# Top-k threshold search in the adjacency phase: bitwise bisection replaced by repeated eight-wide max and match-replace, with the tie count and masking sequence rewritten around it

A Trainium2 kernel in raw Bass, reviewed for correctness before it was run.

## The reference

~~~python
import numpy as np
import jax
import jax.numpy as jnp
def _softmax(x, axis=-1):
    return jax.nn.softmax(x, axis=axis)
def _gelu(x):
    return jax.nn.gelu(x, approximate=True)
def _silu(x):
    return jax.nn.silu(x)
def _sigmoid(x):
    return jax.nn.sigmoid(x)
def _layernorm(x, axis=-1, eps=1e-5):
    m = jnp.mean(x, axis=axis, keepdims=True)
    v = jnp.var(x, axis=axis, keepdims=True)
    return (x - m) / jnp.sqrt(v + eps)
def _scatter_add(tgt, idx, src, axis=0):
    return tgt.at[idx].add(src)
def _segment_sum(src, seg, n):
    return jax.ops.segment_sum(src, seg, n)
kernel_name = 'mk_conv_seq_d1_conv_nhwc64_3acdc1'
def setup_inputs(seed: int = 0):
    np.random.seed(seed)
    _w = jnp.asarray
    def _rec_inputs():
        import jax
        import jax.numpy as jnp
        _gk = jax.random.key(seed)
        x = -0.000125 + 0.9999 * jax.random.normal(jax.random.fold_in(_gk, 1), (8, 128, 512, 64), jnp.float32)
        return x
    x = _rec_inputs()
    def _L0_conv_setup():
        import jax, jax.numpy as jnp
        import numpy as np
        B, C, N, T = (8, 128, 512, 64)
        key = jax.random.key(seed)
        ks = jax.random.split(key, 16)
        s = 0.05
        return {'x': jax.random.normal(ks[0], (B, C, N, T), jnp.float32), 'W_w': jax.random.normal(ks[1], (C, C), jnp.float32) * s, 'W_b': jax.random.normal(ks[2], (C,), jnp.float32) * s, 'conv_w': jax.random.normal(ks[3], (C, C), jnp.float32) * s, 'conv_b': jax.random.normal(ks[4], (C,), jnp.float32) * s, 'theta': jax.random.normal(ks[5], (C, C), jnp.float32) * s, 'memory': jax.random.normal(ks[6], (N, C), jnp.float32) * s, 'a_vec': jax.random.uniform(ks[7], (2 * C, 1), jnp.float32) * s, 'cw': jax.random.normal(ks[8], (N, N), jnp.float32) * s, 'cwa': jax.random.normal(ks[9], (N, N), jnp.float32) * s, 'fc_w': jax.random.normal(ks[10], (1, 2), jnp.float32) * s, 'fc_b': jax.random.normal(ks[11], (1,), jnp.float32) * s, 'emb': jax.random.normal(ks[12], (1, C, N, 1), jnp.float32), 'cheb': jax.random.normal(ks[13], (1, N, N), jnp.float32)}
    _L0_conv_all = _L0_conv_setup()
    _L0_conv_in = {k: v for k, v in _L0_conv_all.items() if k in ('W_w', 'W_b', 'conv_w', 'conv_b', 'theta', 'memory', 'a_vec', 'cw', 'cwa', 'fc_w', 'fc_b', 'emb', 'cheb', )}
    del _L0_conv_all
    return {
        "x": x,
        "L0_conv_W_w": _L0_conv_in["W_w"],
        "L0_conv_W_b": _L0_conv_in["W_b"],
        "L0_conv_conv_w": _L0_conv_in["conv_w"],
        "L0_conv_conv_b": _L0_conv_in["conv_b"],
        "L0_conv_theta": _L0_conv_in["theta"],
        "L0_conv_memory": _L0_conv_in["memory"],
        "L0_conv_a_vec": _L0_conv_in["a_vec"],
        "L0_conv_cw": _L0_conv_in["cw"],
        "L0_conv_cwa": _L0_conv_in["cwa"],
        "L0_conv_fc_w": _L0_conv_in["fc_w"],
        "L0_conv_fc_b": _L0_conv_in["fc_b"],
        "L0_conv_emb": _L0_conv_in["emb"],
        "L0_conv_cheb": _L0_conv_in["cheb"],
    }
def reference(x, L0_conv_W_w, L0_conv_W_b, L0_conv_conv_w, L0_conv_conv_b, L0_conv_theta, L0_conv_memory, L0_conv_a_vec, L0_conv_cw, L0_conv_cwa, L0_conv_fc_w, L0_conv_fc_b, L0_conv_emb, L0_conv_cheb):
    import jax
    import jax.numpy as jnp
    def _L0_conv_ref(x, W_w, W_b, conv_w, conv_b, theta, memory, a_vec, cw, cwa, fc_w, fc_b, emb, cheb):
        import jax, jax.numpy as jnp
        import numpy as np
        B, C, N, T = (8, 128, 512, 64)
        c = x.shape[1]
        skip = x
        xw = jnp.einsum('bcnt,dc->bdnt', x, W_w) + W_b[None, :, None, None]
        x_in = jnp.transpose(xw, (0, 3, 2, 1))
        h = x_in.sum(axis=1)
        Wh1 = h @ a_vec[:c]
        Wh2 = h @ a_vec[c:]
        e = Wh1 + jnp.transpose(Wh2, (0, 2, 1))
        adj_w = e * cw
        scale = 1.0 / jnp.sqrt(jnp.asarray(c, x.dtype))
        adj1 = jax.nn.softmax(jax.nn.relu(jnp.einsum('btnc,mc->bnm', x_in, memory) * scale), axis=-1)
        adj2 = jax.nn.softmax(jax.nn.relu(jnp.einsum('bnc,bmc->bnm', h, h) * scale), axis=-1)
        adj_f = jnp.stack([adj1, adj2], axis=-1) @ fc_w[0] + fc_b[0]
        adj_w = adj_w + adj_f * cwa
        adj_w = jax.nn.softmax(adj_w, axis=-1)
        n = adj_w.shape[-1]
        k = int(n * 0.8)
        _, idx = jax.lax.top_k(adj_w, k)
        bi = jnp.arange(adj_w.shape[0])[:, None, None]
        ni = jnp.arange(n)[None, :, None]
        mask = jnp.zeros_like(adj_w).at[bi, ni, idx].set(1.0)
        adj = adj_w * mask
        xh = jnp.einsum('bcnt,bnm->bcmt', xw, adj)
        xh = jnp.einsum('bcnt,cd->bdnt', xh, theta)
        out = jnp.einsum('bcnt,dc->bdnt', xh, conv_w) + conv_b[None, :, None, None]
        return out * emb + skip
    def _gn(v, G=32, eps=1e-5):
        B_, H_, W_, C_ = v.shape
        g = v.reshape(B_, H_, W_, G, C_ // G)
        m = jnp.mean(g, axis=(1, 2, 4), keepdims=True)
        s = jnp.var(g, axis=(1, 2, 4), keepdims=True)
        return ((g - m) / jnp.sqrt(s + eps)).reshape(v.shape)
    def _ln_c(v, eps=1e-6):
        m = jnp.mean(v, axis=-1, keepdims=True)
        s = jnp.var(v, axis=-1, keepdims=True)
        return (v - m) / jnp.sqrt(s + eps)
    def _ln_t(v, eps=1e-5):
        m = jnp.mean(v, axis=-1, keepdims=True)
        s = jnp.var(v, axis=-1, keepdims=True)
        return (v - m) / jnp.sqrt(s + eps)
    def _to_tokens(v):
        B_, H_, W_, C_ = v.shape
        return v.reshape(B_, H_ * W_, C_)
    def _from_tokens(t, like):
        return t.reshape(like.shape)
    x = _L0_conv_ref(x, L0_conv_W_w, L0_conv_W_b, L0_conv_conv_w, L0_conv_conv_b, L0_conv_theta, L0_conv_memory, L0_conv_a_vec, L0_conv_cw, L0_conv_cwa, L0_conv_fc_w, L0_conv_fc_b, L0_conv_emb, L0_conv_cheb)
    return x
_drawn_inputs = setup_inputs
def setup_inputs(seed=0):
    import zlib
    import numpy as np
    out = dict(_drawn_inputs(seed))
    spreads = {}
    factors = {'L0_conv_W_w': 7.439,
     'L0_conv_W_b': 4.09,
     'L0_conv_conv_w': 3.678,
     'L0_conv_theta': 3.4,
     'L0_conv_memory': 200.0,
     'L0_conv_a_vec': 8.0,
     'L0_conv_cw': 8.0,
     'L0_conv_cwa': 200.0,
     'L0_conv_fc_w': 200.0,
     'L0_conv_conv_b': 8.0}
    for name, (base, spread) in spreads.items():
        noise = np.random.default_rng([zlib.crc32(name.encode()), seed]).standard_normal(out[name].shape)
        drawn = base * np.exp(spread * noise) if base else spread * noise
        out[name] = jnp.asarray(drawn.astype(out[name].dtype))
    for name, factor in factors.items():
        out[name] = (out[name] * factor).astype(out[name].dtype)
    return out
~~~

## The kernel before

This version passed the check below.

~~~python
from contextlib import ExitStack
import numpy as np
import concourse.bass as bass
from concourse import mybir
F32 = mybir.dt.float32
F32R = mybir.dt.float32r
I32 = mybir.dt.int32
ALU = mybir.AluOpType
ACT = mybir.ActivationFunctionType
AX = mybir.AxisListType
B, C, N, T = 8, 128, 512, 64
P = 128
NT = N // P
KEEP = int(N * 0.8)
SCALE = float(np.float32(1.0) / np.sqrt(np.float32(C)))
UNROLL = 4
PARTS = 8
PN = N // PARTS
CN = 16
BITS = 30
SEARCH_UNROLL = 5
ENOUGH = 2 * KEEP - 1 - N
DVE_START = float(ENOUGH - KEEP)
STEPS = 66
CHMIX0, ZSUM0, ZL0, NODE0, SCALED0, ROW0, SUMS0 = 2, 2, 1, 2, 2, 2, PARTS
def build(nc, x, w_nat, w_t, w_b, theta_t, conv_t, conv_b, mem_t, a_vec, cw, cwa, fc, emb, bits_f, bits_i, cand0, sign4, out):
    with ExitStack() as ctx:
        def sb(name, shape, dt=F32):
            return ctx.enter_context(nc.sbuf_tensor(name, shape, dt))
        def ps(name, shape):
            return ctx.enter_context(nc.psum_tensor(name, shape, F32))
        def sem(name):
            return ctx.enter_context(nc.semaphore(name))
        xm = sb("xm", [P, N, T])
        stage = sb("stage", [P, 2, CN, T])
        xs = sb("xs", [P, N])
        adj_hi = sb("adj_hi", [P, NT, N], F32R)
        adj_lo = sb("adj_lo", [P, NT, N], F32R)
        prob = sb("prob", [P, NT, N])
        x_hi = sb("x_hi", [P, 2, N], F32R)
        x_lo = sb("x_lo", [P, 2, N], F32R)
        zsum = sb("zsum", [P, NT, P])
        z_hi = sb("z_hi", [P, 2, NT, P], F32R)
        z_lo = sb("z_lo", [P, 2, NT, P], F32R)
        scaled = sb("scaled", [P, 2, N])
        work = sb("work", [P, 2, 2, N])
        weights = sb("weights", [P, 2, 2, N])
        adj_w = [weights[:, 0, :, :], weights[:, 1, :, :]] + [
            stage[:, s, :, :].rearrange("p n t -> p (n t)").rearrange("p (w m) -> p w m", w=2) for s in range(2)]
        hT = zsum[:, :, :].rearrange("p i d -> p (i d)")
        emb_sb = sb("emb_sb", [P, N])
        memT_sb = sb("memT_sb", [P, N])
        wT_sb = sb("wT_sb", [P, P])
        w_sb, thT_sb, cvT_sb, mixT = (work[:, 0, 0, i * P:(i + 1) * P] for i in range(4))
        pT = work[:, 0, 1, 0:P]
        p_split = sb("p_split", [P, 2, P], F32R)
        pb_row = sb("pb_row", [P, P])
        wb_sb = sb("wb_sb", [P, 1])
        wb_t = sb("wb_t", [P, 1])
        cb_sb = sb("cb_sb", [P, 1])
        a_sb = sb("a_sb", [P, 2])
        fc_sb = sb("fc_sb", [P, 3])
        bitf_sb = sb("bitf_sb", [P, BITS + 1])
        biti_sb = sb("biti_sb", [P, BITS + 1], I32)
        cand0_sb = sb("cand0_sb", [P, NT], I32)
        sign_sb = sb("sign_sb", [P, NT])
        cand = sb("cand", [P, NT], I32)
        miss = sb("miss", [P, NT], I32)
        count = sb("count", [P, NT])
        thr = sb("thr", [P, NT])
        kth = sb("kth", [P, NT])
        n_ge = sb("n_ge", [P, NT])
        n_eq = sb("n_eq", [P, NT])
        ties = sb("ties", [P, NT])
        smax = sb("smax", [P, NT, 2])
        sneg = sb("sneg", [P, NT, 2])
        ssum = sb("ssum", [P, NT, 2])
        coef = sb("coef", [P, NT, 2])
        lmax = sb("lmax", [P, NT])
        lneg = sb("lneg", [P, NT])
        lsum = sb("lsum", [P, NT])
        lrec = sb("lrec", [P, NT])
        wh1 = sb("wh1", [P, NT])
        ps_mix = [ps(f"ps_mix{i}", [P, 2 * N]) for i in range(2)]
        ps_out = [ps(f"ps_out{i}", [P, N]) for i in range(2)]
        ps_e = ps("ps_e", [P, N])
        ps_w = ps("ps_w", [P, N])
        consts_in = sem("consts_in")
        part_in = [sem(f"part_in{i}") for i in range(PARTS)]
        part_out = [sem(f"part_out{i}") for i in range(PARTS)]
        stage_in = [sem(f"stage_in{i}") for i in range(2)]
        adjw_in = [sem(f"adjw_in{i}") for i in range(NT)]
        pre = sem("pre")
        pre_sb = sem("pre_sb")
        xh_ready = sem("xh_ready")
        xl_ready = sem("xl_ready")
        chmix_done = sem("chmix_done")
        zpart = sem("zpart")
        zsum_ready = sem("zsum_ready")
        zh_ready = sem("zh_ready")
        zl_ready = sem("zl_ready")
        node_done = sem("node_done")
        scaled_ready = sem("scaled_ready")
        row_done = sem("row_done")
        sums = sem("sums")
        h_ps = sem("h_ps")
        h_sb = sem("h_sb")
        wh_ps = sem("wh_ps")
        wh1_sb = sem("wh1_sb")
        s_done = sem("s_done")
        smax_ready = sem("smax_ready")
        relu_done = sem("relu_done")
        exp_done = sem("exp_done")
        logit_ready = sem("logit_ready")
        lexp_done = sem("lexp_done")
        attn_ready = sem("attn_ready")
        pool_step = sem("pool_step")
        logit_sum = sem("logit_sum")
        below_ready = sem("below_ready")
        lifted = sem("lifted")
        act_counted = sem("act_counted")
        cand_ready = sem("cand_ready")
        masked = sem("masked")
        ahi_ready = sem("ahi_ready")
        alo_pool = sem("alo_pool")
        alo_dve = sem("alo_dve")
        dve_step = sem("dve_step")
        search_step = sem("search_step")
        N_CONST = 16 * 14
        block = ctx.enter_context(nc.Block())
        @block.sync
        def _(sp):
            for i in range(PARTS):
                sp.dma_start(xm[:, i * PN:(i + 1) * PN, :], x[0, :, i * PN:(i + 1) * PN, :]).then_inc(part_in[i], 16)
                if i == 0:
                    for dst, src in ((w_sb, w_nat), (wT_sb, w_t), (thT_sb, theta_t), (cvT_sb, conv_t), (memT_sb, mem_t),
                                     (emb_sb, emb), (wb_sb, w_b), (cb_sb, conv_b), (a_sb, a_vec)):
                        sp.dma_start(dst if dst in (w_sb, thT_sb, cvT_sb) else dst[:, :], src).then_inc(consts_in, 16)
                    sp.dma_start(fc_sb[:, :], fc.to_broadcast([P, 3])).then_inc(consts_in, 16)
                    for dst, src in ((bitf_sb, bits_f), (biti_sb, bits_i), (cand0_sb, cand0), (sign_sb, sign4)):
                        sp.dma_start(dst[:, :], src).then_inc(consts_in, 16)
            def load_adjw(tiles):
                for i in tiles:
                    for n, w in enumerate((cw, cwa)):
                        sp.dma_start(adj_w[i][:, n, :], w[i * P:(i + 1) * P, :]).then_inc(adjw_in[i], 16)
            def stream_next(b):
                with sp.Fori(0, N // CN // 2) as turn:
                    j = turn * 2
                    for s in range(2):
                        sp.wait_ge(sums, b * T + j * 2 + (2 * s - 2 + SUMS0))
                        sp.dma_start(stage[:, s, :, :], x[b + 1, :, bass.ds(j * CN + s * CN, CN), :]).then_inc(stage_in[s], 16)
            def store(b):
                sp.wait_ge(row_done, b * T + T + ROW0)
                for i in range(PARTS):
                    sp.dma_start(out[b, :, i * PN:(i + 1) * PN, :], xm[:, i * PN:(i + 1) * PN, :]).then_inc(part_out[i], 16)
            load_adjw(range(NT))
            with sp.Fori(0, B - 1) as b:
                sp.wait_ge(masked, b * NT + NT)
                load_adjw((0, 1))
                stream_next(b)
                sp.wait_ge(sums, b * T + T + SUMS0)
                load_adjw((2, 3))
                store(b)
                for i in range(PARTS):
                    sp.wait_ge(part_out[i], b * 16 + 16)
                    sp.dma_start(xm[:, i * PN:(i + 1) * PN, :], x[b + 1, :, i * PN:(i + 1) * PN, :]).then_inc(part_in[i], 16)
            store(B - 1)
            for i in range(PARTS):
                sp.wait_ge(part_out[i], 16 * B)
        @block.tensor
        def _(pe):
            pe.sem_inc(chmix_done, CHMIX0)
            pe.sem_inc(node_done, NODE0)
            pe.wait_ge(consts_in, N_CONST)
            nc.tensor.matmul(ps_e[:, 0:P], thT_sb, cvT_sb, start=True, stop=True).then_inc(pre, 1)
            pe.wait_ge(pre_sb, 1)
            nc.tensor.matmul(ps_w[:, 0:P], w_sb, mixT, start=True, stop=True).then_inc(pre, 1)
            pe.wait_ge(pre_sb, 2)
            nc.tensor.matmul(ps_e[:, 0:P], wb_sb[:, 0:1].to_broadcast([P, P]), mixT, start=True, stop=True).then_inc(pre, 1)
            def adjacency(b):
                pe.wait_ge(sums, b * T + SUMS0)
                pe.wait_ge(scaled_ready, b * T + SCALED0)
                nc.tensor.matmul(ps_out[0][:, :], wT_sb[:, :], xs[:, :], start=True, stop=True).then_inc(h_ps, 1)
                pe.wait_ge(h_sb, b + 1)
                pe.wait_ge(pre_sb, 5)
                nc.tensor.matmul(ps_e[:, :], a_sb[:, 1:2].to_broadcast([P, P]), hT, start=True, stop=True)
                for i in range(NT):
                    last = nc.tensor.matmul(ps_w[:, i:i + 1], hT[:, i * P:(i + 1) * P], a_sb[:, 0:1], start=True, stop=True)
                last.then_inc(wh_ps, 1)
                for i in range(NT):
                    if i >= 2:
                        pe.wait_ge(relu_done, b * NT + i - 1)
                    h_i = hT[:, i * P:(i + 1) * P]
                    nc.tensor.matmul(ps_mix[i % 2][:, 0:N], h_i, memT_sb[:, :], start=True, stop=True)
                    nc.tensor.matmul(ps_mix[i % 2][:, N:2 * N], h_i, hT, start=True, stop=True).then_inc(s_done, 1)
            def channel_mix(g, u):
                pe.wait_ge(xl_ready, g + u + 1)
                pe.wait_ge(zsum_ready, g + u - 1 + ZSUM0)
                o = ps_mix[u % 2]
                for i in range(NT):
                    c = i * 2 * P
                    nc.tensor.matmul(o[:, c:c + 2 * P], x_hi[:, u % 2, i * P:(i + 1) * P], p_split[:, :, :].rearrange("p s d -> p (s d)"), start=True, stop=False)
                    last = nc.tensor.matmul(o[:, c:c + P], x_lo[:, u % 2, i * P:(i + 1) * P], p_split[:, 0, :], start=False, stop=True)
                last.then_inc(chmix_done, 1)
            def node_mix(g, u):
                pe.wait_ge(zl_ready, g + u + 1 + ZL0)
                pe.wait_ge(scaled_ready, g + u - 1 + SCALED0)
                o = ps_out[u % 2][:, :]
                for i in range(NT):
                    nc.tensor.matmul(o, z_hi[:, u % 2, i, :], adj_hi[:, i, :], start=i == 0, stop=False)
                    nc.tensor.matmul(o, z_hi[:, u % 2, i, :], adj_lo[:, i, :], start=False, stop=False)
                    last = nc.tensor.matmul(o, z_lo[:, u % 2, i, :], adj_hi[:, i, :], start=False, stop=i == NT - 1)
                last.then_inc(node_done, 1)
            def batch(b):
                adjacency(b)
                pe.wait_ge(alo_pool, b * 3 + 3)
                pe.wait_ge(alo_dve, b + 1)
                channel_mix(b * T, 0)
                with pe.Fori(0, T // UNROLL - 1) as turn:
                    t = turn * UNROLL
                    g = b * T + t
                    for u in range(UNROLL):
                        channel_mix(g, u + 1)
                        node_mix(g, u)
                t = T - UNROLL
                g = b * T + t
                for u in range(UNROLL):
                    if u < UNROLL - 1:
                        channel_mix(g, u + 1)
                    node_mix(g, u)
            with pe.Fori(0, B) as b:
                batch(b)
        @block.scalar
        def _(act):
            act.wait_ge(pre, 1)
            nc.scalar.copy(mixT, ps_e[:, 0:P]).then_inc(pre_sb, 1)
            act.wait_ge(pre, 2)
            nc.scalar.copy(pT, ps_w[:, 0:P]).then_inc(pre_sb, 1)
            act.wait_ge(pre_sb, 2)
            nc.scalar.copy(p_split[:, 0, :], pT).then_inc(pre_sb, 1)
            nc.scalar.mul(wb_t[:, :], wb_sb[:, :], float(T))
            act.wait_ge(pre, 3)
            nc.scalar.copy(pb_row[:, :], ps_e[:, 0:P]).then_inc(pre_sb, 1)
            def adjacency(b):
                act.wait_ge(h_ps, b + 1)
                act.wait_ge(pre_sb, 5)
                nc.scalar.activation(hT, ps_out[0][:, :], ACT.Identity, bias=wb_t[:, 0:1]).then_inc(h_sb, 1)
                def exps(i):
                    act.wait_ge(smax_ready, b * NT + i + 1)
                    if i >= 2:
                        act.wait_ge(logit_ready, b * NT + i - 1)
                    w = work[:, i % 2, :, :]
                    nc.scalar.activation(w.rearrange("p s m -> p (s m)"), ps_mix[i % 2][:, :], ACT.Relu, scale=SCALE).then_inc(relu_done, 1)
                    act.wait_ge(relu_done, b * NT + i + 1)
                    nc.scalar.activation(w[:, 0, :], w[:, 0, :], ACT.Exp, bias=sneg[:, i, 0:1], accum_out=ssum[:, i, 0:1])
                    nc.scalar.activation(w[:, 1, :], w[:, 1, :], ACT.Exp, bias=sneg[:, i, 1:2], accum_out=ssum[:, i, 1:2]).then_inc(exp_done, 1)
                def row_exp(i):
                    act.wait_ge(logit_ready, b * NT + i + 1)
                    nc.scalar.activation(prob[:, i, :], prob[:, i, :], ACT.Exp, bias=lneg[:, i:i + 1], accum_out=lsum[:, i:i + 1]).then_inc(lexp_done, 1)
                exps(0)
                exps(1)
                row_exp(0)
                exps(2)
                row_exp(1)
                exps(3)
                row_exp(2)
                row_exp(3)
                with act.Fori(0, BITS // SEARCH_UNROLL) as turn:
                    k = turn * SEARCH_UNROLL
                    for v in range(SEARCH_UNROLL):
                        act.wait_ge(cand_ready, b * (BITS + 1) + k + v + 1)
                        for i in range(2):
                            last = nc.scalar.activation(work[:, 0, i, :], prob[:, i, :], ACT.Sign, bias=cand[:, i:i + 1].bitcast(F32), accum_out=count[:, i:i + 1])
                        last.then_inc(act_counted, 1)
                for i in range(NT):
                    act.wait_ge(masked, b * NT + i + 1)
                    nc.scalar.copy(adj_hi[:, i, :], prob[:, i, :]).then_inc(ahi_ready, 1)
            def split_x(t, g, u):
                act.wait_ge(chmix_done, g + u - 1 + CHMIX0)
                nc.scalar.copy(x_hi[:, u % 2, :], xm[:, :, bass.ds(t + u, 1)].rearrange("p n o -> p (n o)")).then_inc(xh_ready, 1)
            def split_z(g, u):
                act.wait_ge(zsum_ready, g + u + 1 + ZSUM0)
                act.wait_ge(node_done, g + u - 1 + NODE0)
                nc.scalar.copy(z_hi[:, u % 2, :, :], zsum[:, :, :]).then_inc(zh_ready, 1)
            def batch(b):
                adjacency(b)
                for i in range(PARTS):
                    act.wait_ge(part_in[i], b * 16 + 16)
                for u in range(2):
                    split_x(0, b * T, u)
                with act.Fori(0, T // UNROLL - 1) as turn:
                    t = turn * UNROLL
                    g = b * T + t
                    for u in range(UNROLL):
                        split_z(g, u)
                        split_x(t, g, u + 2)
                t = T - UNROLL
                g = b * T + t
                for u in range(UNROLL):
                    split_z(g, u)
                    if u < UNROLL - 2:
                        split_x(t, g, u + 2)
            with act.Fori(0, B) as b:
                batch(b)
        @block.gpsimd
        def _(pool):
            pool.sem_inc(row_done, ROW0)
            def column(t, u):
                return xm[:, :, bass.ds(t + u, 1)].rearrange("p n o -> p (n o)")
            def split_x(t, g, u):
                pool.wait_ge(xh_ready, g + u + 1)
                pool.nop(nofuse=True)
                nc.gpsimd.tensor_tensor(x_lo[:, u % 2, :], column(t, u), x_hi[:, u % 2, :], ALU.subtract).then_inc(xl_ready, 1)
            def add_skip(t, g, u):
                pool.wait_ge(scaled_ready, g + u + 1 + SCALED0)
                pool.nop(nofuse=True)
                nc.gpsimd.tensor_tensor(column(t, u), scaled[:, u % 2, :], column(t, u), ALU.add).then_inc(row_done, 1)
            def adjacency(b):
                for i in range(NT):
                    w0 = work[:, i % 2, 0, :]
                    pool.wait_ge(attn_ready, b * NT + i + 1)
                    nc.gpsimd.tensor_tensor(w0, w0, adj_w[i][:, 1, :], ALU.mult).then_inc(pool_step, 1)
                    pool.wait_ge(pool_step, b * NT + i + 1)
                    nc.gpsimd.tensor_tensor(prob[:, i, :], prob[:, i, :], w0, ALU.add).then_inc(logit_sum, 1)
                for i in (2, 3):
                    pool.wait_ge(below_ready, b * 2 + i - 1)
                    w = work[:, i % 2, 1, :]
                    nc.gpsimd.tensor_tensor(w, w, prob[:, i, :], ALU.add).then_inc(lifted, 1)
                for i in range(NT - 1):
                    pool.wait_ge(ahi_ready, b * NT + i + 1)
                    nc.gpsimd.tensor_tensor(adj_lo[:, i, :], prob[:, i, :], adj_hi[:, i, :], ALU.subtract).then_inc(alo_pool, 1)
            def batch(b):
                adjacency(b)
                for i in range(PARTS):
                    pool.wait_ge(part_in[i], b * 16 + 16)
                for u in range(3):
                    split_x(0, b * T, u)
                with pool.Fori(0, T // UNROLL - 1) as turn:
                    t = turn * UNROLL
                    g = b * T + t
                    for u in range(UNROLL):
                        split_x(t, g, u + 3)
                        add_skip(t, g, u)
                t = T - UNROLL
                g = b * T + t
                for u in range(UNROLL):
                    if u < UNROLL - 3:
                        split_x(t, g, u + 3)
                    add_skip(t, g, u)
            with pool.Fori(0, B) as b:
                batch(b)
        @block.vector
        def _(dve):
            dve.sem_inc(zsum_ready, ZSUM0)
            dve.sem_inc(zl_ready, ZL0)
            dve.sem_inc(scaled_ready, SCALED0)
            dve.wait_ge(pre_sb, 4)
            nc.vector.tensor_tensor(p_split[:, 1, :], pT, p_split[:, 0, :], ALU.subtract).then_inc(pre_sb, 1)
            for i in range(PARTS):
                dve.wait_ge(part_in[i], 16)
                nc.vector.tensor_reduce(xs[:, i * PN:(i + 1) * PN], xm[:, i * PN:(i + 1) * PN, :], AX.X, ALU.add).then_inc(sums, 1)
            def adjacency(b):
                steps = [0]
                def step(instruction):
                    steps[0] += 1
                    instruction.then_inc(dve_step, 1)
                    return steps[0]
                def after(n):
                    dve.wait_ge(dve_step, b * STEPS + n)
                def score_max(i):
                    dve.wait_ge(s_done, b * NT + i + 1)
                    n = step(nc.vector.tensor_reduce(smax[:, i, :], ps_mix[i % 2][:, :].rearrange("p (s m) -> p s m", s=2), AX.X, ALU.max))
                    after(n)
                    nc.vector.tensor_scalar(sneg[:, i, :], smax[:, i, :], 0.0, -SCALE, ALU.max, ALU.mult).then_inc(smax_ready, 1)
                def attention(i):
                    dve.wait_ge(exp_done, b * NT + i + 1)
                    dve.wait_ge(adjw_in[i], b * 32 + 32)
                    w0, w1 = work[:, i % 2, 0, :], work[:, i % 2, 1, :]
                    n1 = step(nc.vector.reciprocal(coef[:, i, :], ssum[:, i, :]))
                    step(nc.vector.scalar_tensor_tensor(prob[:, i, :], ps_e[:, :], wh1[:, i:i + 1], adj_w[i][:, 0, :], ALU.add, ALU.mult))
                    after(n1)
                    n3 = step(nc.vector.tensor_tensor(coef[:, i, :], coef[:, i, :], fc_sb[:, 0:2], ALU.mult))
                    after(n3)
                    n4 = step(nc.vector.tensor_scalar(w1, w1, coef[:, i, 1:2], fc_sb[:, 2:3], ALU.mult, ALU.add))
                    after(n4)
                    nc.vector.scalar_tensor_tensor(w0, w0, coef[:, i, 0:1], w1, ALU.mult, ALU.add).then_inc(attn_ready, 1)
                def row_max(i):
                    dve.wait_ge(logit_sum, b * NT + i + 1)
                    n = step(nc.vector.tensor_reduce(lmax[:, i:i + 1], prob[:, i, :], AX.X, ALU.max))
                    after(n)
                    nc.vector.tensor_scalar(lneg[:, i:i + 1], lmax[:, i:i + 1], -1.0, None, ALU.mult).then_inc(logit_ready, 1)
                def normalise(i):
                    dve.wait_ge(lexp_done, b * NT + i + 1)
                    n = step(nc.vector.reciprocal(lrec[:, i:i + 1], lsum[:, i:i + 1]))
                    after(n)
                    return step(nc.vector.tensor_scalar(prob[:, i, :], prob[:, i, :], lrec[:, i:i + 1], None, ALU.mult))
                score_max(0)
                score_max(1)
                dve.wait_ge(wh_ps, b + 1)
                n = step(nc.vector.tensor_copy(wh1[:, :], ps_w[:, 0:NT]))
                after(n)
                attention(0)
                score_max(2)
                attention(1)
                row_max(0)
                score_max(3)
                row_max(1)
                attention(2)
                normalise(0)
                attention(3)
                normalise(1)
                row_max(2)
                row_max(3)
                normalise(2)
                n = normalise(3)
                after(n)
                nc.vector.tensor_copy(cand[:, :], cand0_sb[:, :]).then_inc(cand_ready, 1)
                with dve.Fori(0, BITS // SEARCH_UNROLL) as turn:
                    k = turn * SEARCH_UNROLL
                    for v in range(SEARCH_UNROLL):
                        dve.wait_ge(cand_ready, b * (BITS + 1) + k + v + 1)
                        for i in range(2, NT):
                            last = nc.vector.tensor_scalar(work[:, 1, i - 2, :], prob[:, i, :], cand[:, i:i + 1].bitcast(F32), DVE_START, ALU.is_ge, ALU.add, accum_out=count[:, i:i + 1])
                        last.then_inc(search_step, 1)
                        dve.wait_ge(search_step, b * 2 * BITS + k * 2 + 2 * v + 1)
                        dve.wait_ge(act_counted, b * BITS + k + v + 1)
                        nc.vector.tensor_scalar(miss[:, :], count[:, :], float(ENOUGH), bitf_sb[:, bass.ds(k + v, 1)], ALU.is_lt, ALU.mult).then_inc(search_step, 1)
                        dve.wait_ge(search_step, b * 2 * BITS + k * 2 + 2 * v + 2)
                        nc.vector.scalar_tensor_tensor(cand[:, :], miss[:, :], biti_sb[:, bass.ds(k + v + 1, 1)], cand[:, :], ALU.bitwise_xor, ALU.bitwise_xor).then_inc(cand_ready, 1)
                dve.wait_ge(cand_ready, b * (BITS + 1) + BITS + 1)
                n = step(nc.vector.tensor_tensor(thr[:, :], cand[:, :].bitcast(F32), sign_sb[:, :], ALU.mult))
                after(n)
                V = nc.vector
                def each(tiles, make):
                    ns = [step(make(i, prob[:, i, :], work[:, i % 2, 0, :], work[:, i % 2, 1, :])) for i in tiles]
                    after(ns[-1])
                lift = [work[:, i % 2, i // 2, :] for i in range(NT)]
                for i in (2, 3):
                    V.tensor_scalar(lift[i], prob[:, i, :], thr[:, i:i + 1], 2.0, ALU.is_lt, ALU.mult).then_inc(below_ready, 1)
                each((0, 1), lambda i, p, w, q: V.tensor_scalar(w, p, thr[:, i:i + 1], 2.0, ALU.is_lt, ALU.mult))
                each((0, 1), lambda i, p, w, q: V.tensor_tensor(w, w, p, ALU.add))
                each((0, 1), lambda i, p, w, q: V.tensor_reduce(kth[:, i:i + 1], w, AX.X, ALU.min))
                each((0, 1), lambda i, p, w, q: V.tensor_scalar(w, p, kth[:, i:i + 1], 0.0, ALU.is_ge, ALU.add, accum_out=n_ge[:, i:i + 1]))
                dve.wait_ge(lifted, b * 2 + 2)
                each((2, 3), lambda i, p, w, q: V.tensor_reduce(kth[:, i:i + 1], lift[i], AX.X, ALU.min))
                for pair in range(NT // 2):
                    tiles = (2 * pair, 2 * pair + 1)
                    if pair == 1:
                        each(tiles, lambda i, p, w, q: V.tensor_scalar(w, p, kth[:, i:i + 1], 0.0, ALU.is_ge, ALU.add, accum_out=n_ge[:, i:i + 1]))
                    each(tiles, lambda i, p, w, q: V.tensor_tensor(q, w, p, ALU.mult))
                    each(tiles, lambda i, p, w, q: V.tensor_scalar(w, p, kth[:, i:i + 1], 0.0, ALU.is_equal, ALU.add, accum_out=n_eq[:, i:i + 1]))
                    each(tiles, lambda i, p, w, q: V.tensor_tensor_scan(p, w, w, 0.0, ALU.add, ALU.max))
                    each(tiles, lambda i, p, w, q: V.tensor_tensor(p, p, w, ALU.mult))
                    each(tiles, lambda i, p, w, q: V.tensor_scalar(ties[:, i:i + 1], n_eq[:, i:i + 1], n_ge[:, i:i + 1], float(KEEP), ALU.subtract, ALU.add))
                    for i in tiles:
                        V.scalar_tensor_tensor(prob[:, i, :], prob[:, i, :], ties[:, i:i + 1], work[:, i % 2, 1, :], ALU.is_le, ALU.mult).then_inc(masked, 1)
                dve.wait_ge(ahi_ready, b * NT + NT)
                V.tensor_tensor(adj_lo[:, NT - 1, :], prob[:, NT - 1, :], adj_hi[:, NT - 1, :], ALU.subtract).then_inc(alo_dve, 1)
                assert steps[0] == STEPS, steps
            def sum_z(g, u):
                v = ps_mix[u % 2][:, :].rearrange("p (i s d) -> p i s d", i=NT, s=2)
                dve.wait_ge(chmix_done, g + u + 1 + CHMIX0)
                dve.wait_ge(zl_ready, g + u + ZL0)
                nc.vector.tensor_tensor(zsum[:, :, :], v[:, :, 1, :], pb_row[:, :].rearrange("p (o d) -> p o d", o=1).to_broadcast([P, NT, P]), ALU.add).then_inc(zpart, 1)
                dve.wait_ge(zpart, g + u + 1)
                nc.vector.tensor_tensor(zsum[:, :, :], v[:, :, 0, :], zsum[:, :, :], ALU.add).then_inc(zsum_ready, 1)
            def sum_time(t, g, u):
                s, half = u // 2, u % 2
                if half == 0:
                    dve.wait_ge(stage_in[s], stage_count(g))
                nc.vector.tensor_reduce(xs[:, bass.ds((t + u) * (CN // 2), CN // 2)],
                                        stage[:, s, half * CN // 2:(half + 1) * CN // 2, :], AX.X, ALU.add).then_inc(sums, 1)
            def stage_count(g):
                return g * (16 // UNROLL) + 16
            def split_z(g, u):
                dve.wait_ge(zh_ready, g + u + 1)
                nc.vector.tensor_tensor(z_lo[:, u % 2, :, :], zsum[:, :, :], z_hi[:, u % 2, :, :], ALU.subtract).then_inc(zl_ready, 1)
            def scale_out(g, u):
                dve.wait_ge(node_done, g + u + 1 + NODE0)
                dve.wait_ge(row_done, g + u - 1 + ROW0)
                nc.vector.scalar_tensor_tensor(scaled[:, u % 2, :], ps_out[u % 2][:, :], cb_sb[:, 0:1], emb_sb[:, :], ALU.add, ALU.mult).then_inc(scaled_ready, 1)
            def batch(b, next_batch):
                adjacency(b)
                sum_z(b * T, 0)
                if next_batch:
                    sum_time(0, b * T, 0)
                split_z(b * T, 0)
                with dve.Fori(0, T // UNROLL - 1) as turn:
                    t = turn * UNROLL
                    g = b * T + t
                    for u in range(UNROLL):
                        sum_z(g, u + 1)
                        if next_batch:
                            sum_time_at(t, g, u + 1)
                        split_z(g, u + 1)
                        scale_out(g, u)
                t = T - UNROLL
                g = b * T + t
                for u in range(UNROLL):
                    if u < UNROLL - 1:
                        sum_z(g, u + 1)
                        if next_batch:
                            sum_time_at(t, g, u + 1)
                        split_z(g, u + 1)
                    scale_out(g, u)
            def sum_time_at(t, g, u):
                if u < UNROLL:
                    sum_time(t, g, u)
                else:
                    sum_time(t + UNROLL, g + UNROLL, u - UNROLL)
            with dve.Fori(0, B - 1) as b:
                batch(b, True)
            batch(B - 1, False)
def kernel(**inputs):
    from concourse import bacc
    from concourse.bass_utils import run_bass_kernel_spmd
    a = {k: np.asarray(v) for k, v in inputs.items()}
    t = lambda m: np.ascontiguousarray(m.T)
    pow2 = np.append(2.0 ** np.arange(BITS - 1, -1, -1), 0.0)
    first = np.array([-2 ** 31 + 2 ** (BITS - 1)] * 2 + [2 ** (BITS - 1)] * 2, np.int64).astype(np.int32)
    data = [
        ("x", a["x"]),
        ("w_nat", a["L0_conv_W_w"]),
        ("w_t", t(a["L0_conv_W_w"])),
        ("w_b", a["L0_conv_W_b"].reshape(C, 1)),
        ("theta_t", t(a["L0_conv_theta"])),
        ("conv_t", t(a["L0_conv_conv_w"])),
        ("conv_b", a["L0_conv_conv_b"].reshape(C, 1)),
        ("mem_t", t(a["L0_conv_memory"])),
        ("a_vec", t(a["L0_conv_a_vec"].reshape(2, C))),
        ("cw", a["L0_conv_cw"]),
        ("cwa", a["L0_conv_cwa"]),
        ("fc", np.concatenate([a["L0_conv_fc_w"].reshape(1, 2), a["L0_conv_fc_b"].reshape(1, 1)], axis=1)),
        ("emb", a["L0_conv_emb"].reshape(C, N)),
        ("bits_f", np.tile(pow2.astype(np.float32), (P, 1))),
        ("bits_i", np.tile(pow2.astype(np.int32), (P, 1))),
        ("cand0", np.tile(first, (P, 1))),
        ("sign4", np.tile(np.array([-1, -1, 1, 1], np.float32), (P, 1))),
    ]
    nc = bacc.Bacc("TRN2", target_bir_lowering=False, num_devices=1)
    arrays, args = {}, []
    for name, v in data:
        v = np.ascontiguousarray(v)
        arrays[name + "_dram"] = v
        args.append(nc.dram_tensor(name + "_dram", v.shape, mybir.dt.from_np(v.dtype), kind="ExternalInput").ap())
    out = nc.dram_tensor("out_dram", (B, C, N, T), F32, kind="ExternalOutput").ap()
    build(nc, *args, out)
    r = run_bass_kernel_spmd(nc, [arrays], core_ids=[0])
    return r.results[0]["out_dram"]
~~~

## The change

The change finds each row's 409th largest probability as the 104th smallest. ScalarE negates the probabilities into `work`, and VectorE runs 13 rounds of `max` (eight values) with `match_replace` between rounds, so the last value of the last round is the exact threshold. ScalarE then counts greater minus smaller entries with `Sign` and an accumulator, writing the unwanted elementwise result into PSUM banks idle at that point. VectorE turns that count into the number of ties to keep and masks the rows two tiles at a time, without the bit tables, the candidate updates or the GpSimd helper step.

~~~diff
--- before.py
+++ after.py
@@ -3,9 +3,8 @@
 import concourse.bass as bass
 from concourse import mybir
 F32 = mybir.dt.float32
 F32R = mybir.dt.float32r
-I32 = mybir.dt.int32
 ALU = mybir.AluOpType
 ACT = mybir.ActivationFunctionType
 AX = mybir.AxisListType
 B, C, N, T = 8, 128, 512, 64
@@ -16,15 +15,15 @@
 UNROLL = 4
 PARTS = 8
 PN = N // PARTS
 CN = 16
-BITS = 30
-SEARCH_UNROLL = 5
-ENOUGH = 2 * KEEP - 1 - N
-DVE_START = float(ENOUGH - KEEP)
-STEPS = 66
-CHMIX0, ZSUM0, ZL0, NODE0, SCALED0, ROW0, SUMS0 = 2, 2, 1, 2, 2, 2, PARTS
-def build(nc, x, w_nat, w_t, w_b, theta_t, conv_t, conv_b, mem_t, a_vec, cw, cwa, fc, emb, bits_f, bits_i, cand0, sign4, out):
+RANKS = 8
+ROUNDS = (N - KEEP + 1) // RANKS
+assert ROUNDS * RANKS == N - KEEP + 1
+GONE = -2.0
+STEPS = 50
+CHMIX0, ZSUM0, ZL0, NODE0, SCALED0, ROW0, SUMS0, SEARCH0 = 2, 2, 1, 2, 2, 2, PARTS, NT
+def build(nc, x, w_nat, w_t, w_b, theta_t, conv_t, conv_b, mem_t, a_vec, cw, cwa, fc, emb, out):
     with ExitStack() as ctx:
         def sb(name, shape, dt=F32):
             return ctx.enter_context(nc.sbuf_tensor(name, shape, dt))
         def ps(name, shape):
@@ -59,18 +58,11 @@
         wb_t = sb("wb_t", [P, 1])
         cb_sb = sb("cb_sb", [P, 1])
         a_sb = sb("a_sb", [P, 2])
         fc_sb = sb("fc_sb", [P, 3])
-        bitf_sb = sb("bitf_sb", [P, BITS + 1])
-        biti_sb = sb("biti_sb", [P, BITS + 1], I32)
-        cand0_sb = sb("cand0_sb", [P, NT], I32)
-        sign_sb = sb("sign_sb", [P, NT])
-        cand = sb("cand", [P, NT], I32)
-        miss = sb("miss", [P, NT], I32)
-        count = sb("count", [P, NT])
-        thr = sb("thr", [P, NT])
+        small8 = sb("small8", [P, NT, RANKS])
         kth = sb("kth", [P, NT])
-        n_ge = sb("n_ge", [P, NT])
+        balance = sb("balance", [P, NT])
         n_eq = sb("n_eq", [P, NT])
         ties = sb("ties", [P, NT])
         smax = sb("smax", [P, NT, 2])
         sneg = sb("sneg", [P, NT, 2])
@@ -115,19 +107,21 @@
         lexp_done = sem("lexp_done")
         attn_ready = sem("attn_ready")
         pool_step = sem("pool_step")
         logit_sum = sem("logit_sum")
-        below_ready = sem("below_ready")
-        lifted = sem("lifted")
-        act_counted = sem("act_counted")
-        cand_ready = sem("cand_ready")
+        prob_ready = sem("prob_ready")
+        neg_ready = sem("neg_ready")
+        balanced = sem("balanced")
         masked = sem("masked")
         ahi_ready = sem("ahi_ready")
         alo_pool = sem("alo_pool")
         alo_dve = sem("alo_dve")
         dve_step = sem("dve_step")
         search_step = sem("search_step")
-        N_CONST = 16 * 14
+        N_CONST = 16 * 10
+        SEARCH_STEPS = NT * (2 * ROUNDS - 1)
+        def negated(i):
+            return work[:, i % 2, i // 2, :]
         block = ctx.enter_context(nc.Block())
         @block.sync
         def _(sp):
             for i in range(PARTS):
@@ -136,10 +130,8 @@
                     for dst, src in ((w_sb, w_nat), (wT_sb, w_t), (thT_sb, theta_t), (cvT_sb, conv_t), (memT_sb, mem_t),
                                      (emb_sb, emb), (wb_sb, w_b), (cb_sb, conv_b), (a_sb, a_vec)):
                         sp.dma_start(dst if dst in (w_sb, thT_sb, cvT_sb) else dst[:, :], src).then_inc(consts_in, 16)
                     sp.dma_start(fc_sb[:, :], fc.to_broadcast([P, 3])).then_inc(consts_in, 16)
-                    for dst, src in ((bitf_sb, bits_f), (biti_sb, bits_i), (cand0_sb, cand0), (sign_sb, sign4)):
-                        sp.dma_start(dst[:, :], src).then_inc(consts_in, 16)
             def load_adjw(tiles):
                 for i in tiles:
                     for n, w in enumerate((cw, cwa)):
                         sp.dma_start(adj_w[i][:, n, :], w[i * P:(i + 1) * P, :]).then_inc(adjw_in[i], 16)
@@ -264,15 +256,15 @@
                 row_exp(1)
                 exps(3)
                 row_exp(2)
                 row_exp(3)
-                with act.Fori(0, BITS // SEARCH_UNROLL) as turn:
-                    k = turn * SEARCH_UNROLL
-                    for v in range(SEARCH_UNROLL):
-                        act.wait_ge(cand_ready, b * (BITS + 1) + k + v + 1)
-                        for i in range(2):
-                            last = nc.scalar.activation(work[:, 0, i, :], prob[:, i, :], ACT.Sign, bias=cand[:, i:i + 1].bitcast(F32), accum_out=count[:, i:i + 1])
-                        last.then_inc(act_counted, 1)
+                for i in range(NT):
+                    act.wait_ge(prob_ready, b * NT + i + 1)
+                    nc.scalar.mul(negated(i), prob[:, i, :], -1.0).then_inc(neg_ready, 1)
+                act.wait_ge(search_step, b * SEARCH_STEPS + SEARCH_STEPS + SEARCH0)
+                for i, unused in enumerate((ps_e, ps_w, *ps_out)):
+                    last = nc.scalar.activation(unused[:, :], prob[:, i, :], ACT.Sign, bias=small8[:, i, RANKS - 1:RANKS], accum_out=balance[:, i:i + 1])
+                    last.then_inc(balanced, 1)
                 for i in range(NT):
                     act.wait_ge(masked, b * NT + i + 1)
                     nc.scalar.copy(adj_hi[:, i, :], prob[:, i, :]).then_inc(ahi_ready, 1)
             def split_x(t, g, u):
@@ -321,12 +313,8 @@
                     pool.wait_ge(attn_ready, b * NT + i + 1)
                     nc.gpsimd.tensor_tensor(w0, w0, adj_w[i][:, 1, :], ALU.mult).then_inc(pool_step, 1)
                     pool.wait_ge(pool_step, b * NT + i + 1)
                     nc.gpsimd.tensor_tensor(prob[:, i, :], prob[:, i, :], w0, ALU.add).then_inc(logit_sum, 1)
-                for i in (2, 3):
-                    pool.wait_ge(below_ready, b * 2 + i - 1)
-                    w = work[:, i % 2, 1, :]
-                    nc.gpsimd.tensor_tensor(w, w, prob[:, i, :], ALU.add).then_inc(lifted, 1)
                 for i in range(NT - 1):
                     pool.wait_ge(ahi_ready, b * NT + i + 1)
                     nc.gpsimd.tensor_tensor(adj_lo[:, i, :], prob[:, i, :], adj_hi[:, i, :], ALU.subtract).then_inc(alo_pool, 1)
             def batch(b):
@@ -353,8 +341,9 @@
         def _(dve):
             dve.sem_inc(zsum_ready, ZSUM0)
             dve.sem_inc(zl_ready, ZL0)
             dve.sem_inc(scaled_ready, SCALED0)
+            dve.sem_inc(search_step, SEARCH0)
             dve.wait_ge(pre_sb, 4)
             nc.vector.tensor_tensor(p_split[:, 1, :], pT, p_split[:, 0, :], ALU.subtract).then_inc(pre_sb, 1)
             for i in range(PARTS):
                 dve.wait_ge(part_in[i], 16)
@@ -392,9 +381,9 @@
                 def normalise(i):
                     dve.wait_ge(lexp_done, b * NT + i + 1)
                     n = step(nc.vector.reciprocal(lrec[:, i:i + 1], lsum[:, i:i + 1]))
                     after(n)
-                    return step(nc.vector.tensor_scalar(prob[:, i, :], prob[:, i, :], lrec[:, i:i + 1], None, ALU.mult))
+                    nc.vector.tensor_scalar(prob[:, i, :], prob[:, i, :], lrec[:, i:i + 1], None, ALU.mult).then_inc(prob_ready, 1)
                 score_max(0)
                 score_max(1)
                 dve.wait_ge(wh_ps, b + 1)
                 n = step(nc.vector.tensor_copy(wh1[:, :], ps_w[:, 0:NT]))
@@ -411,48 +400,40 @@
                 normalise(1)
                 row_max(2)
                 row_max(3)
                 normalise(2)
-                n = normalise(3)
-                after(n)
-                nc.vector.tensor_copy(cand[:, :], cand0_sb[:, :]).then_inc(cand_ready, 1)
-                with dve.Fori(0, BITS // SEARCH_UNROLL) as turn:
-                    k = turn * SEARCH_UNROLL
-                    for v in range(SEARCH_UNROLL):
-                        dve.wait_ge(cand_ready, b * (BITS + 1) + k + v + 1)
-                        for i in range(2, NT):
-                            last = nc.vector.tensor_scalar(work[:, 1, i - 2, :], prob[:, i, :], cand[:, i:i + 1].bitcast(F32), DVE_START, ALU.is_ge, ALU.add, accum_out=count[:, i:i + 1])
-                        last.then_inc(search_step, 1)
-                        dve.wait_ge(search_step, b * 2 * BITS + k * 2 + 2 * v + 1)
-                        dve.wait_ge(act_counted, b * BITS + k + v + 1)
-                        nc.vector.tensor_scalar(miss[:, :], count[:, :], float(ENOUGH), bitf_sb[:, bass.ds(k + v, 1)], ALU.is_lt, ALU.mult).then_inc(search_step, 1)
-                        dve.wait_ge(search_step, b * 2 * BITS + k * 2 + 2 * v + 2)
-                        nc.vector.scalar_tensor_tensor(cand[:, :], miss[:, :], biti_sb[:, bass.ds(k + v + 1, 1)], cand[:, :], ALU.bitwise_xor, ALU.bitwise_xor).then_inc(cand_ready, 1)
-                dve.wait_ge(cand_ready, b * (BITS + 1) + BITS + 1)
-                n = step(nc.vector.tensor_tensor(thr[:, :], cand[:, :].bitcast(F32), sign_sb[:, :], ALU.mult))
-                after(n)
+                normalise(3)
+                def smallest(i):
+                    return nc.vector.max(small8[:, i, :], negated(i)).then_inc(search_step, 1)
+                with dve.Fori(0, ROUNDS - 1) as r:
+                    done = b * SEARCH_STEPS + r * (2 * NT)
+                    for i in range(NT):
+                        dve.wait_ge(neg_ready, b * NT + i + 1)
+                        dve.wait_ge(search_step, done + SEARCH0 - NT + i + 1)
+                        smallest(i)
+                    for i in range(NT):
+                        dve.wait_ge(search_step, done + SEARCH0 + i + 1)
+                        nc.vector.match_replace(negated(i), small8[:, i, :], negated(i), GONE).then_inc(search_step, 1)
+                done = b * SEARCH_STEPS + (ROUNDS - 1) * 2 * NT
+                for i in range(NT):
+                    dve.wait_ge(search_step, done + SEARCH0 - NT + i + 1)
+                    smallest(i)
+                dve.wait_ge(search_step, b * SEARCH_STEPS + SEARCH_STEPS + SEARCH0)
                 V = nc.vector
+                after(step(V.tensor_scalar(kth[:, :], small8[:, :, RANKS - 1], -1.0, None, ALU.mult)))
                 def each(tiles, make):
                     ns = [step(make(i, prob[:, i, :], work[:, i % 2, 0, :], work[:, i % 2, 1, :])) for i in tiles]
                     after(ns[-1])
-                lift = [work[:, i % 2, i // 2, :] for i in range(NT)]
-                for i in (2, 3):
-                    V.tensor_scalar(lift[i], prob[:, i, :], thr[:, i:i + 1], 2.0, ALU.is_lt, ALU.mult).then_inc(below_ready, 1)
-                each((0, 1), lambda i, p, w, q: V.tensor_scalar(w, p, thr[:, i:i + 1], 2.0, ALU.is_lt, ALU.mult))
-                each((0, 1), lambda i, p, w, q: V.tensor_tensor(w, w, p, ALU.add))
-                each((0, 1), lambda i, p, w, q: V.tensor_reduce(kth[:, i:i + 1], w, AX.X, ALU.min))
-                each((0, 1), lambda i, p, w, q: V.tensor_scalar(w, p, kth[:, i:i + 1], 0.0, ALU.is_ge, ALU.add, accum_out=n_ge[:, i:i + 1]))
-                dve.wait_ge(lifted, b * 2 + 2)
-                each((2, 3), lambda i, p, w, q: V.tensor_reduce(kth[:, i:i + 1], lift[i], AX.X, ALU.min))
                 for pair in range(NT // 2):
-                    tiles = (2 * pair, 2 * pair + 1)
-                    if pair == 1:
-                        each(tiles, lambda i, p, w, q: V.tensor_scalar(w, p, kth[:, i:i + 1], 0.0, ALU.is_ge, ALU.add, accum_out=n_ge[:, i:i + 1]))
-                    each(tiles, lambda i, p, w, q: V.tensor_tensor(q, w, p, ALU.mult))
+                    lo, hi = 2 * pair, 2 * pair + 2
+                    tiles = range(lo, hi)
+                    each(tiles, lambda i, p, w, q: V.scalar_tensor_tensor(q, p, kth[:, i:i + 1], p, ALU.is_ge, ALU.mult))
                     each(tiles, lambda i, p, w, q: V.tensor_scalar(w, p, kth[:, i:i + 1], 0.0, ALU.is_equal, ALU.add, accum_out=n_eq[:, i:i + 1]))
+                    dve.wait_ge(balanced, b * NT + hi)
+                    n = step(V.tensor_tensor(ties[:, lo:hi], n_eq[:, lo:hi], balance[:, lo:hi], ALU.subtract))
                     each(tiles, lambda i, p, w, q: V.tensor_tensor_scan(p, w, w, 0.0, ALU.add, ALU.max))
+                    step(V.tensor_scalar(ties[:, lo:hi], ties[:, lo:hi], 0.5, float(KEEP - N // 2), ALU.mult, ALU.add))
                     each(tiles, lambda i, p, w, q: V.tensor_tensor(p, p, w, ALU.mult))
-                    each(tiles, lambda i, p, w, q: V.tensor_scalar(ties[:, i:i + 1], n_eq[:, i:i + 1], n_ge[:, i:i + 1], float(KEEP), ALU.subtract, ALU.add))
                     for i in tiles:
                         V.scalar_tensor_tensor(prob[:, i, :], prob[:, i, :], ties[:, i:i + 1], work[:, i % 2, 1, :], ALU.is_le, ALU.mult).then_inc(masked, 1)
                 dve.wait_ge(ahi_ready, b * NT + NT)
                 V.tensor_tensor(adj_lo[:, NT - 1, :], prob[:, NT - 1, :], adj_hi[:, NT - 1, :], ALU.subtract).then_inc(alo_dve, 1)
@@ -515,10 +496,8 @@
     from concourse import bacc
     from concourse.bass_utils import run_bass_kernel_spmd
     a = {k: np.asarray(v) for k, v in inputs.items()}
     t = lambda m: np.ascontiguousarray(m.T)
-    pow2 = np.append(2.0 ** np.arange(BITS - 1, -1, -1), 0.0)
-    first = np.array([-2 ** 31 + 2 ** (BITS - 1)] * 2 + [2 ** (BITS - 1)] * 2, np.int64).astype(np.int32)
     data = [
         ("x", a["x"]),
         ("w_nat", a["L0_conv_W_w"]),
         ("w_t", t(a["L0_conv_W_w"])),
@@ -531,12 +510,8 @@
         ("cw", a["L0_conv_cw"]),
         ("cwa", a["L0_conv_cwa"]),
         ("fc", np.concatenate([a["L0_conv_fc_w"].reshape(1, 2), a["L0_conv_fc_b"].reshape(1, 1)], axis=1)),
         ("emb", a["L0_conv_emb"].reshape(C, N)),
-        ("bits_f", np.tile(pow2.astype(np.float32), (P, 1))),
-        ("bits_i", np.tile(pow2.astype(np.int32), (P, 1))),
-        ("cand0", np.tile(first, (P, 1))),
-        ("sign4", np.tile(np.array([-1, -1, 1, 1], np.float32), (P, 1))),
     ]
     nc = bacc.Bacc("TRN2", target_bir_lowering=False, num_devices=1)
     arrays, args = {}, []
     for name, v in data:
~~~

## The check

The check is the build for the chip, then a run in the instruction-level simulator with its race detector on. The run must end, and the outputs must be finite and agree with the reference within bounds. The ways it can end:

A. it passes
B. a data race: two accesses to the same memory (SBUF, PSUM or DRAM) that nothing orders, a PSUM bank conflict among them
C. a semaphore race: a wait that different increments can meet, or an increment or clear that is not ordered with a wait and can change what the wait sees
D. deadlock or hang: instructions wait on each other for ever, whether the build finds the cycle, the simulator stops, or the run times out
E. NaN or inf turns up in an output or on the way
F. wrong values: finite, but they differ from the reference by more than the check allows
G. a read of memory that was never written or still holds another tile's data, or an access out of bounds
H. the build refuses the kernel: no space, an operand or instruction that the hardware rules do not allow, or a check of the builder such as low-precision accumulation
I. the chip stops the program with an error

## The review, before the run

**Search counts.** `KEEP` is 409, so `N - KEEP + 1` is 104, or 13 rounds of 8. `search_step` starts at 4. A batch adds 12·8 + 4 = 100, which equals `SEARCH_STEPS`.

In round r, `smallest(i)` waits for `done + i + 1`, which is the increment of `match_replace(i)` in round r-1. `match_replace(i)` waits for `done + 4 + i + 1`, which is `smallest(i)` of the same round. The peeled last round waits for `b*100 + 96 + i + 1`, which is correct. Only VectorE increments this semaphore, in order. ScalarE's wait for `b*100 + 104` cannot be overtaken, because the next batch's search needs `neg_ready`.

**dve_step.** Score maxima 4, `wh1` 1, attention 16, row maxima 4, reciprocals 4, `kth` 1, and two pairs of 10 make 50, matching `STEPS`. `N_CONST` covers ten loads, which is right.

**prob.** `normalise` increments `prob_ready` in tile order. The negation waits for it, and VectorE's later reads of `prob` are ordered through `neg_ready`. The scan overwrites `prob` only after `dve.wait_ge(balanced, b * NT + hi)`, so the `Sign` reads are finished.

**negated(i).** The four slices of `work` are distinct. ScalarE writes them after `row_exp(3)`, which waits for `logit_ready`. That implies `logit_sum`, so GpSimd and the attention code have finished with `work`.

**PSUM.** `ps_e`, `ps_w` and both `ps_out` tensors are one bank each. The VectorE readers of `ps_e` and `ps_w`, and the previous batch's reads of `ps_out` in `scale_out`, come before the search. TensorE is parked on `alo_pool` and `alo_dve`, which follow `balanced`. No bank collision is visible.

**Numerics.** `balance` is n_gt − n_lt, so 0.5·(n_eq − balance) + 153 equals 409 − n_gt. With n_eq = 1, n_gt = 408 and n_lt = 103 this gives 1. `GONE = -2.0` lies below every negated probability. Underflowed zeros can tie heavily, but masking them either way leaves zero.

**Deadlock.** The chain `prob_ready`, `neg_ready`, `search_step`, `balanced`, `masked`, `ahi_ready` has no cycle.

**Least trusted: `work[:, i % 2, 1, :]` between the two pairs.** Pair 0 ends with two instructions that read the q slices:

`V.scalar_tensor_tensor(prob[:, i, :], prob[:, i, :], ties[:, i:i + 1], work[:, i % 2, 1, :], ALU.is_le, ALU.mult).then_inc(masked, 1)`

They increment `masked`, and VectorE never waits on that semaphore. Pair 1 now opens with `V.scalar_tensor_tensor(q, p, kth[:, i:i + 1], p, ALU.is_ge, ALU.mult)`. Tile 2 writes `work[:, 0, 1, :]`, which tile 0's masking instruction reads. Tile 3 writes `work[:, 1, 1, :]`, which tile 1's reads. The last `after` precedes the masking pair and the next follows the q writes, so no semaphore separates reader from writer.

The old code was covered by accident. Pair 1 began with the `n_ge` count, which wrote only w (`work[:, i % 2, 0, :]`), and its `after` completed before q was rewritten. Removing `n_ge` removed that wait.

This is a write after a read on one in-order engine. The Trainium skill's VectorE page says the pipeline drain between VectorE operations does not replace a semaphore for a same-engine read-after-write; it does not settle the reverse direction. The values would probably be right. The question is whether the race detector accepts program order here. The kernel elsewhere guards exactly this kind of hazard: `dve.wait_ge(zl_ready, g + u + ZL0)` in `sum_z` protects `zsum` only from VectorE's own earlier `split_z` read. Every other same-engine reuse checked has a wait or a cross-engine chain. This one has neither.

**Other doubts.** The operand order of `max` and `match_replace`, and one replacement per duplicate, are not confirmed by older code in this kernel.

Chances: A 37%, B 50%, C 2%, D 2%, E 1%, F 4%, G 1%, H 3%, I 0%.

Forecast: B

## The result

The version failed with a data race.

~~~text
RaceCondition: Single-core race (core 0)
WRITE(work) without proper synchronization with prior op READ(work) which is DVE instruction #166, but this WRITE is only synchronized with DVE instructions through #165.
Prior Instruction I-1211 : DVE TensorScalarPtr wait:S[dve_step]>=R[DVE_tmp_1208] out=[dt.float32@prob_set:[[2048, 128], [1, 512]]] in=[dt.float32@prob_set:[[2048, 128], [1, 512]], dt.float32@ties_set:[[4, 128], [1, 1]], dt.float32@work_set+512:[[2048, 128], [1, 512]]] op0=AluOpType.is_le reverse0=False op1=AluOpType.mult reverse1=False apply_transpose=False is_tensor_scalar_addr=False is_scalar_tensor_tensor=True is_tensor_tensor_scan=False negate_second_output=False  update:S[masked]++1
Current Instruction I-1213 : DVE TensorScalarPtr out=[dt.float32@work_set+512:[[2048, 128], [1, 512]]] in=[dt.float32@prob_set+1024:[[2048, 128], [1, 512]], dt.float32@kth_set+2:[[4, 128], [1, 1]], dt.float32@prob_set+1024:[[2048, 128], [1, 512]]] op0=AluOpType.is_ge reverse0=False op1=AluOpType.mult reverse1=False apply_transpose=False is_tensor_scalar_addr=False is_scalar_tensor_tensor=True is_tensor_tensor_scan=False negate_second_output=False  update:S[dve_step]++1
~~~

## The repair

A later version passed the same check. Against the failing version:

~~~diff
--- before.py
+++ after.py
@@ -402,20 +402,23 @@
                 row_max(3)
                 normalise(2)
                 normalise(3)
+                def after_search(n):
+                    dve.wait_ge(search_step, n + SEARCH0)
+                    dve.nop(nofuse=True)
                 def smallest(i):
-                    return nc.vector.max(small8[:, i, :], negated(i)).then_inc(search_step, 1)
+                    nc.vector.max(small8[:, i, :], negated(i)).then_inc(search_step, 1)
                 with dve.Fori(0, ROUNDS - 1) as r:
                     done = b * SEARCH_STEPS + r * (2 * NT)
                     for i in range(NT):
                         dve.wait_ge(neg_ready, b * NT + i + 1)
-                        dve.wait_ge(search_step, done + SEARCH0 - NT + i + 1)
+                        after_search(done - NT + i + 1)
                         smallest(i)
                     for i in range(NT):
-                        dve.wait_ge(search_step, done + SEARCH0 + i + 1)
+                        after_search(done + i + 1)
                         nc.vector.match_replace(negated(i), small8[:, i, :], negated(i), GONE).then_inc(search_step, 1)
                 done = b * SEARCH_STEPS + (ROUNDS - 1) * 2 * NT
                 for i in range(NT):
-                    dve.wait_ge(search_step, done + SEARCH0 - NT + i + 1)
+                    after_search(done - NT + i + 1)
                     smallest(i)
                 dve.wait_ge(search_step, b * SEARCH_STEPS + SEARCH_STEPS + SEARCH0)
                 V = nc.vector
@@ -426,6 +429,8 @@
                 for pair in range(NT // 2):
                     lo, hi = 2 * pair, 2 * pair + 2
                     tiles = range(lo, hi)
+                    if pair:
+                        dve.wait_ge(masked, b * NT + lo)
                     each(tiles, lambda i, p, w, q: V.scalar_tensor_tensor(q, p, kth[:, i:i + 1], p, ALU.is_ge, ALU.mult))
                     each(tiles, lambda i, p, w, q: V.tensor_scalar(w, p, kth[:, i:i + 1], 0.0, ALU.is_equal, ALU.add, accum_out=n_eq[:, i:i + 1]))
                     dve.wait_ge(balanced, b * NT + hi)
~~~

## Which parts matter

Each of these was run through the same check:

- only the part of the repair at lines 405 to 406 (from `def smallest(i):`) of the failing version: failed with a data race, as before
- only the part of the repair at lines 429 to 429 (from `each(tiles, lambda i, p, w, q: V.scalar_tensor_tensor(q, p, kth[:, i:i`) of the failing version: passed the check

## Why

**The fault.** Each trip of the masking loop over `pair` ends with two instructions that read the q slices, `work[:, i % 2, 1, :]`:

`V.scalar_tensor_tensor(prob[:, i, :], prob[:, i, :], ties[:, i:i + 1], work[:, i % 2, 1, :], ALU.is_le, ALU.mult).then_inc(masked, 1)`

They increment `masked`, not `dve_step`, and VectorE never waits on `masked`. The next trip opens by overwriting those slices:

`each(tiles, lambda i, p, w, q: V.scalar_tensor_tensor(q, p, kth[:, i:i + 1], p, ALU.is_ge, ALU.mult))`

Tile 2 has the same parity as tile 0, so it writes the slice that tile 0's masking instruction reads. Tiles 3 and 1 share the other slice in the same way.

**The arithmetic.** In a batch, steps 1 to 30 run through the `kth` negation. Pair 0 adds steps 31 to 40, and the last is the `p * w` multiply of tile 1. The wait `after(40)` comes next, then the two masking instructions, then the q writes of tiles 2 and 3 as steps 41 and 42. Only after those does `after(42)` come. No wait lies between reader and writer.

The tool's numbers agree. In the first batch, counting VectorE instructions from 1:
- the `p_split` subtract is 1 and the part reductions are 8;
- score maxima are 8, `wh1` is 1, attention is 20, row maxima are 8 and normalisation is 8;
- the search is 100, the `kth` negation is 1, and pair 0 up to its last multiply is 10.

That sums to 165. The masking instruction of tile 0 is therefore #166, and the write is "only synchronized with DVE instructions through #165". The operands match too. `work_set+512` is `work[:, 0, 1, :]`, the prior instruction uses `prob_set` and `ties_set` at offset 0 (tile 0), and the current one uses `prob_set+1024` and `kth_set+2` (tile 2).

**Why the earlier version passed.** Its pair 1 began with the `n_ge` count, which wrote `work[:, i % 2, 0, :]` and `n_ge` but not the q slices, and ended in an `after`. Waiting for that later VectorE step also covered the masking instructions before it. The count moved to ScalarE, and the wait went with it.

**The repair.** The lines that matter are:

`if pair:`
`dve.wait_ge(masked, b * NT + lo)`

In pair 1 `lo` is 2. The wait asks for `b * 4 + 2`, which is four increments per earlier batch plus both masks of pair 0. Both q writes then follow the completion of both reads. The run with this part alone passed, so it is sufficient. It is a real order on instruction completion, so it removes the unordered access and does not just hide it from the checker.

The `after_search` helper with `dve.nop(nofuse=True)` and the dropped `return` in `smallest` have nothing to do with this failure. The version that passed with only the `masked` wait has none of them. The part at lines 405 to 406 alone failed with a data race, as before.

**Not settled.** No run shows what the `nop` lines are for. The tool stopped at the tile 0 and tile 2 pair, so the matching tile 1 and tile 3 pair was never reported separately. It follows from the code, and the same wait covers it. Whether the failing version would have computed the right values was not run.

## On a chip

Nothing shown settles this: it is a write after a read on one in-order engine, with one other VectorE instruction between reader and writer, so harm would need the later write to overtake an earlier instruction's reads. The Trainium skill's page "VectorE: DVE Perf Modes" measures stale data between two instructions only for a same-engine read after a write, and there one intervening VectorE instruction removed it. On that footing the fault is probably harmless in practice, but no page or run here guarantees it.

## The review in hindsight

The review named the failing pair of instructions and the right letter. The deciding step was to list the waits around the q slices across the two trips of the pair loop: "The last `after` precedes the masking pair and the next follows the q writes, so no semaphore separates reader from writer." The tool later reported exactly that pair of accesses.

The comparison with the old code was equally useful. It explained that the removed `n_ge` count had carried the missing order, and the passing run with only the `masked` wait agrees with it.

The review left open whether the detector accepts program order on one engine, and gave a pass 37 percent. It had evidence on that point in `dve.wait_ge(zl_ready, g + u + ZL0)`, a wait whose direct purpose is VectorE's own earlier read. Its remaining doubt about the operand order of `max` and `match_replace` is closed for the simulator by the passing version, which leaves those operands unchanged. The handling of duplicates is settled only as far as the checked inputs contain duplicates that matter.

## What to carry to other kernels

When a change deletes a step or moves it to another engine, list what the deleted step's wait ordered besides its own result. A later same-engine wait may have been the only thing covering an earlier read. In hand-synchronised code, check the last reader of a scratch slice in one trip against its first writer in the next, same engine included, because this race detector does not accept program order on VectorE as synchronisation. An increment on a semaphore that the writing engine never waits on, directly or through another engine, orders nothing for that writer.
